# A change to a kernel

A Trainium2 kernel in raw Bass. Each change is traced through the code before it is run; then its result is given, and at the end why.

## The inputs

The reference program's inputs, by name, type and shape:

~~~text
x: float32 [12500, 64]
src: int32 [200000]
dst: int32 [200000]
edge_attr_32: float32 [200000, 32]
edge_weight: float32 [200000]
edge_weight_n2: float32 [200000]
L0_gnn_Wf1: float32 [160, 64]
L0_gnn_bf1: float32 [64]
L0_gnn_Ws1: float32 [160, 64]
L0_gnn_bs1: float32 [64]
L0_gnn_gw1: float32 [64]
L0_gnn_gb1: float32 [64]
L0_gnn_gm1: float32 [64]
L0_gnn_Wf2: float32 [160, 64]
L0_gnn_bf2: float32 [64]
L0_gnn_Ws2: float32 [160, 64]
L0_gnn_bs2: float32 [64]
L0_gnn_gw2: float32 [64]
L0_gnn_gb2: float32 [64]
L0_gnn_gm2: float32 [64]
L1_gnn_W: float32 [64, 64]
L1_gnn_b: float32 [64]
L1_gnn_deg_coeff: float32 [2]
L1_gnn_coeff_param: float32 [3]
L1_gnn_scale_param: float32 [1]
~~~

## The kernel

This version passes the check below. Parts that the changes do not touch are left out, as marked.

~~~python
from contextlib import ExitStack
import numpy as np
import concourse.bass as bass
from concourse import mybir
P = 128
N, E, D, DA = 12500, 200000, 64, 32
TILES = 4
COLS = TILES * P
NT = -(-N // P)
NP = NT * P
GROUPS = 2 * (-(-E // (4 * COLS)))
PAIRS = GROUPS // 2
NB = 4
TRIPS = GROUPS // NB
HALF = GROUPS * COLS
EP = 2 * HALF
SLOTS = 2 * TILES
CH = 7
CHUNKS = NT // CH
CP = CHUNKS // 2
CW = CH * D
SEARCH = 448
ACCS = 4
AHEAD = 1
RUNS = SLOTS // ACCS
AROWS = NP + P
PADS_FROM = (N - (P - 1) * NT) * D
ZW = AROWS // P * D // 2
ZI = 28 * D
CLEARS = EP // P * D // ZI
GATE_MIN = -44.0
EPS = 1e-5
SIM_EPS = 1e-8
SLOPE = 0.01
assert GROUPS % NB == 0 and NT % (2 * CH) == 0 and SEARCH * SEARCH == EP and RUNS == 2 and N > (P - 1) * NT
ALU = mybir.AluOpType
ACT = mybir.ActivationFunctionType
AX = mybir.AxisListType
# ... lines 39 to 41 left out
ds = bass.ds
class Steps:
    def __init__(self, engine, sem):
        self.engine, self.sem, self.total, self.k, self.at = engine, sem, 0, 0, 0
    def begin(self, trip=0, per=0):
        self.at, self.k = self.total + trip * per, 0
    def end(self, trips=1, per=None):
        assert per is None or per == self.k, (per, self.k)
        self.total += trips * self.k
        self.at, self.k = self.total, 0
    def then(self, instruction):
        self.k += 1
        instruction.then_inc(self.sem, 1)
        self.engine.wait_ge(self.sem, self.at + self.k)
def gnn(nc, x, dst_rows, dst_blocks, dst_prev, block_last, seam_dst, src_g, dst_e, adj_e, deg_e,
        attr_t, conv, W, b, deg_coeff, coeff_param, scale_param, out):
    with ExitStack() as ctx:
        def sb(name, shape, dt=F32):
            return ctx.enter_context(nc.sbuf_tensor(name, shape, dt))
        def psum(name, shape):
            return ctx.enter_context(nc.psum_tensor(name, shape, F32))
        def sem(name):
            return ctx.enter_context(nc.semaphore(name))
        def two(name):
            return [sem(f"{name}_{i}") for i in range(2)]
        def each(name):
            return [sem(f"{name}_{i}") for i in range(NB)]
        def dram(name, shape, dt=F32):
            return nc.dram_tensor(name, shape, dt).ap()
# ... lines 71 to 77 left out
        inj_groups = inj_d[0:EP].rearrange("(g p r) f -> g p (r f)", p=P, r=SLOTS)
        sums_groups = sums_d[0:EP].rearrange("(g p r) f -> g p (r f)", p=P, r=SLOTS)
        ahead_pairs = ahead_d.rearrange("(n p) f -> p n f", p=P)
        same_groups = same_d.rearrange("(g c) -> g c", c=COLS)
        ident = sb("ident", [P, P])
        ones = sb("ones", [P, P])
        before = sb("before", [P, P])
        zeros = sb("zeros", [P, ZW])
        node_id_i = sb("node_id_i", [P, NT + 1], I32)
        node_id = sb("node_id", [P, NT + 1])
        drop_i = sb("drop_i", [P, NT + 1], I32)
        drop = sb("drop", [P, NT + 1])
        w_dst = sb("w_dst", [P, 2, 2, P])
        w_src = sb("w_src", [P, 2, 2, P])
        w_attr = sb("w_attr", [2 * DA + 1, 2, 2, P])
        norm_w = sb("norm_w", [P, 2, 3, D])
        w_lin = sb("w_lin", [D + 1, D])
        coef_in = sb("coef_in", [P, 6])
# ... lines 96 to 102 left out
        H = sb("H", [P, NT * D])
        X = sb("X", [P, NT * D])
# ... lines 105 to 115 left out
        seam_row = sb("seam_row", [P, D])
        inj = sb("inj", [P, NB, SLOTS * D])
        same = sb("same", [P, NB, COLS], BF16)
        attr = sb("attr", [2 * DA + 1, NB, COLS])
        G = sb("G", [P, NB, SLOTS * D])
        xd_t = sb("xd_t", [P, 2, COLS])
        arena = sb("arena", [P, 16800])
        def carve():
            at = [0]
            def tile(*shape, dt=F32):
                n = int(np.prod(shape))
                view = arena[:, at[0]:at[0] + n]
                at[0] += n
                if dt != F32:
                    view = view.bitcast(dt)
                names = "abc"[:len(shape)]
                sizes = dict(zip(names[1:], shape[1:]))
                return view.rearrange(f"p ({' '.join(names)}) -> p {' '.join(names)}", **sizes) if len(shape) > 1 else view
            return tile
# ... lines 135 to 140 left out
        first, valid, row = tile(NT + 1), tile(NT), tile(NT)
# ... lines 142 to 145 left out
        xs_t = tile(2, COLS)
        gv = tile(2, 2, COLS)
        soft, msg = tile(COLS), tile(COLS)
        sum_t = tile(2, COLS)
        sums = tile(2, SLOTS * D)
# ... lines 151 to 157 left out
        earlier = tile(SLOTS, P)
# ... lines 159 to 164 left out
        ps_gv = psum("ps_gv", [P, 2, 2, COLS])
# ... lines 166 to 170 left out
        s_weights = sem("weights_loaded")
# ... lines 172 to 183 left out
        s_petick = sem("pe_waited")
# ... lines 185 to 222 left out
        s_ahead_in = two("ahead_loaded")
        s_load = each("group_loaded")
        s_attr = each("attr_loaded")
        s_gath = each("src_rows_gathered")
        s_injt = sem("inj_turned")
        s_scan = sem("dst_rows_carried")
        s_gt = sem("src_rows_turned")
        s_xs = sem("src_rows_copied")
        s_gates = sem("gates_ready")
        s_fold = sem("gates_clamped")
        s_soft = sem("softplus_ready")
        s_lns = sem("gates_activated")
        s_msg = sem("messages_ready")
# ... lines 236 to 258 left out
        def done(rnd, h, buf, back=0):
            return h * NB + (rnd * GROUPS + buf + 1 + NB - back)
        def cdone(rnd, h, buf, back=0):
            return h * 2 + (rnd * CHUNKS + buf + 1 + NB - back)
        def scattered(rnd, h):
            return h * (16 * CH) + 16 * CH * (rnd * CP + 1)
        def put_done(engine, rnd, h, buf):
            if rnd or not at_start(h):
                engine.wait_ge(s_scat[buf], scattered(rnd, h) - 16 * CH)
        def tabled(rnd, h, back=0):
            return h * 16 + 16 * (rnd * CP + 2 - back)
        def stored(rnd, h, buf, back=0):
            return h * (8 * NB) + 16 * (rnd * PAIRS + buf // 2 + 2 - back)
        def loaded(amount, layer, h):
            return h * amount + amount * (layer * TRIPS + 1)
        def slots_of(layer, buf):
            return SLOTS - (layer < AHEAD and buf % 2)
        def gathered(layer, h, buf):
            each_trip = 16 * slots_of(layer, buf)
            return h * each_trip + (16 * TRIPS * sum(slots_of(k, buf) for k in range(layer)) + each_trip)
        def added(h, buf, run):
            return h * (8 * SLOTS * NB) + 16 * (buf * SLOTS + run * ACCS) // 2
        def put_before(engine, h, buf):
            for half in range(2):
                if buf > 1 or not at_start(h):
                    engine.wait_ge(s_added[half], added(h, buf, 0) - 8 * SLOTS)
        def at_start(h):
            return isinstance(h, int) and h == 0
        def all_trips(engine, body, trips):
            body(0)
            with engine.Fori(1, trips) as i:
                body(i)
        def chunk(h, buf):
            return ds(h * (2 * CW) + buf * CW, CW)
        def ccols(h, buf):
            return ds(h * (2 * CH) + buf * CH, CH)
        halves = [slice(k * (NT // 2) * D, (k + 1) * (NT // 2) * D) for k in range(2)]
        def nodes(ap):
            return ap.rearrange("(p t) f -> p (t f)", p=P)
        def by_node(ap):
            return ap.rearrange("p (c f) -> p c f", f=D)
        def across(ap, n):
            return ap.unsqueeze(1).to_broadcast([P, n, ap.shape[1]])
        def along(ap, n):
            return ap.unsqueeze(2).to_broadcast([P, ap.shape[1], n])
        def turned(ap, j):
            return ap.rearrange("p (q j) -> p q j", j=TILES)[:, :, j]
        def pipeline(engine, *stages, steps=None, per=0, n=NB, trips=TRIPS, peel=0):
            def step(i, buf):
                for stage_, lag in stages:
                    h = i + (buf - lag) // n
                    if not isinstance(h, int) or 0 <= h < trips:
                        stage_(h, (buf - lag) % n)
            lags = [lag for _, lag in stages]
            head, tail = max(1, -(-max(lags) // n)) + peel, trips + min(0, *lags) // n
            if steps:
                steps.begin()
            for k in range(n * head):
                step(k // n, k % n)
            if steps:
                steps.end()
            with engine.Fori(head, tail) as i:
                if steps:
                    steps.begin(i - head, per)
                for buf in range(n):
                    step(i, buf)
            if steps:
                steps.end(tail - head, per)
                steps.begin()
            for k in range(n * tail, n * trips + max(lags)):
                step(k // n, k % n)
            if steps:
                steps.end()
        block = ctx.enter_context(nc.Block())
        @block.sync
        def _(sp):
            def load(out_, in_, s):
                sp.dma_start(out_, in_).then_inc(s, 16)
            load(src_idx[:], src_g, s_srcs)
            load(last_i, block_last.to_broadcast([P, SEARCH]), s_search)
# ... lines 339 to 349 left out
            with sp.Fori(0, CP) as i:
                for buf in range(2):
                    sp.wait_ge(s_ahead[buf], i * (16 * CH) + 16 * CH)
                    load(ahead_pairs[:, ccols(i, buf)], by_node(agg[:, buf]), s_ahead_st[buf])
            for buf in range(2):
                sp.wait_ge(s_ahead_st[buf], 16 * (CP + 1))
            sp.wait_ge(s_same_set, 1)
            load(same_d.rearrange("(p c) -> p c", p=P), same_all, s_same)
            sp.wait_ge(s_tiles, 1)
            for layer, (Wf, bf, Ws, bs, gw, gb, gm) in enumerate(conv):
                for k, (w, bias) in enumerate(((Wf, bf), (Ws, bs))):
                    for s in range(2):
                        o = slice(s * D, (s + 1) * D)
                        load(w_dst[o, layer, k, o], w[0:D, :], s_weights)
                        load(w_src[o, layer, k, o], w[D:2 * D, :], s_weights)
                        load(w_attr[s * DA:(s + 1) * DA, layer, k, o], w[2 * D:, :], s_weights)
                        load(w_attr[2 * DA:2 * DA + 1, layer, k, o], bias, s_weights)
                for k, v in enumerate((gw, gb, gm)):
                    load(norm_w[:, layer, k, :], v.to_broadcast([P, D]), s_weights)
            load(w_lin[0:D, :], W, s_weights)
            load(w_lin[D:D + 1, :], b, s_weights)
            sp.wait_ge(s_same, 16)
            for layer in range(3):
                for buf in range(2):
                    sp.wait_ge(s_scat[buf], scattered(layer, CP - 1))
                sp.wait_ge(s_sget, 16 * (layer + 1))
                load(inj_d[1:2, :], seam_get[0:1, :], s_sput)
                sp.wait_ge(s_sput, 16 * (layer + 1))
                def load_rows(h, buf):
                    g = h * NB + buf
                    sp.wait_ge(s_injt, done(layer, h, buf, NB))
                    load(inj[:, buf], inj_groups[ds(g, 1)].rearrange("a p c -> p (a c)"), s_load[buf])
                    sp.wait_ge(s_scan if layer == 2 else s_sumt, done(layer, h, buf, NB))
                    for half in range(2):
                        load(same[half * D:(half + 1) * D, buf],
                             same_groups[ds(g + half * GROUPS, 1), :].to_broadcast([D, COLS]), s_load[buf])
                def load_ahead(h, buf):
                    if buf % 2 and layer < AHEAD:
                        sp.wait_ge(s_gt, done(layer, h, buf, NB))
                        load(G[:, buf, (SLOTS - 1) * D:],
                             ahead_pairs[:, ds(h * (NB // 2) + buf // 2, 1)].rearrange("p a f -> p (a f)"),
                             s_ahead_in[buf // 2])
                def load_attr(h, buf):
                    sp.wait_ge(s_gates, done(layer, h, buf, NB))
                    load(attr[0:2 * DA, buf], attr_t[ds(h * NB + buf, 1)].rearrange("a k c -> k (a c)"), s_attr[buf])
                def store_sums(h, buf):
                    g = h * NB + buf
                    sp.wait_ge(s_sums, done(layer, h, buf))
                    load(sums_groups[ds(g, 1)].rearrange("a p c -> p (a c)"), sums[:, buf % 2], s_stored[buf % 2])
                for buf in range(2):
                    load_rows(0, buf)
                if layer == 2:
                    pipeline(sp, (load_rows, -2))
                    break
                load_attr(0, 0)
                pipeline(sp, (load_attr, -1), (load_rows, -2), (load_ahead, 0), (store_sums, 3))
                for buf in range(2):
                    sp.wait_ge(s_stored[buf], stored(layer, TRIPS - 1, 2))
                load(seam_row[:], sums_d[EP - 2:EP - 1, :].to_broadcast([P, D]), s_seam)
                table_out = nodes((h_d, wh_d)[layer])
                with sp.Fori(0, CP) as i:
                    for buf in range(2):
                        sp.wait_ge(s_stage, cdone(layer + 1, i, buf))
                        load(table_out[:, chunk(i, buf)], stage[:, buf], s_table[buf])
                if layer == 0:
                    sp.wait_ge(s_hcopy, cdone(0, CP - 1, 1))
                    load(H[P - 1:P, PADS_FROM:NT * D], zeros[0:1, 0:NT * D - PADS_FROM], s_pads)
            for half in range(2):
                sp.wait_ge(s_added[half], 8 * GROUPS * SLOTS)
            def load_sums(h, buf):
                sp.wait_ge(s_fused, cdone(0, h, buf, 2))
                for a in range(ACCS):
                    load(fin[:, buf, a], nodes(acc_d[a][0:NP])[:, chunk(h, buf)], s_fin[buf])
            def store_result(h, buf):
                sp.wait_ge(s_result, cdone(0, h, buf))
                load(nodes(out)[:, chunk(h, buf)], z[:, buf], s_out_st[buf])
            pipeline(sp, (load_sums, 0), (store_result, 2), n=2, trips=CP)
            for buf in range(2):
                sp.wait_ge(s_out_st[buf], 16 * (CP + 1))
        @block.gpsimd
        def _(pool):
# ... lines 431 to 440 left out
            def wait(s, value):
                pool.wait_ge(s, value)
                pool.sem_inc(s_ptick, 1)
            def src_of(g, k):
                return src_idx[:, g * SLOTS + k:g * SLOTS + k + 1]
            def gather(out_, table_in, index, s):
                pool.indirect_dma_start(out_, None, table_in, bass.IndirectOffsetOnAxis(ap=index, axis=0)).then_inc(s, 16)
            def gather_ahead(begin, end):
                for i in range(begin, end):
                    for buf in range(2):
                        wait(s_ahead_st[buf], i * 16 + 16)
                        for c in range(CH):
                            pair = (i * 2 + buf) * CH + c
                            gather(agg[:, buf, c * D:(c + 1) * D], x, src_of(2 * pair + 1, SLOTS - 1), s_ahead[buf])
# ... lines 455 to 458 left out
            def find_column(h, buf, c):
                if c == 0:
                    wait(s_bidx, cdone(0, h, buf))
                gather(block_rows[:, buf, c], dst_blocks, block_idx[:, buf, c:c + 1], s_rows[buf])
            def put_column(layer, h, buf, c):
                if c == 0:
                    wait(s_pnodes, cdone(layer, h, buf))
                    wait(s_stage, cdone(layer, h, buf))
                if layer == 0 and buf == 0 and c == 0 and at_start(h):
                    gather_ahead(CP // 2, CP)
                    for half in range(2):
                        pool.wait_ge(s_cleared[half], 8 * CLEARS)
                pool.indirect_dma_start(
                    inj_d, bass.IndirectOffsetOnAxis(ap=put_nodes[:, buf, c:c + 1], axis=0),
                    stage[:, buf, c * D:(c + 1) * D], None).then_inc(s_scat[buf], 16)
            for layer in range(3):
                stages = []
# ... lines 476 to 489 left out
                def gather_group(g, first=0, to=SLOTS):
                    h, buf = g // NB, g % NB
                    if first == 0:
                        wait(s_gt if layer < 2 else s_used, done(layer if layer < 2 else 0, h, buf, NB))
                    for k in range(first, to):
                        if layer < AHEAD and buf % 2 and k == SLOTS - 1:
                            continue
                        gather(G[:, buf, k * D:(k + 1) * D], table_in, src_of(g, k), s_gath[buf])
                def add_run(g, run):
                    h, buf = g // NB, g % NB
                    if run == 0:
                        wait(s_pidx, done(0, h, buf))
                        wait(s_put, done(0, h, buf))
                    for a in range(ACCS):
                        half = a // (ACCS // 2)
                        if a % (ACCS // 2) == 0 and (run or g):
                            wait(s_added[half], added(h, buf, run))
                        k = run * ACCS + a
                        pool.indirect_dma_start(
                            acc_d[a], bass.IndirectOffsetOnAxis(ap=put_idx[:, g % 2, k:k + 1], axis=0),
                            put[:, g % 2, k * D:(k + 1) * D], None, compute_op=ALU.add).then_inc(s_added[half], 16)
                if layer == 2:
                    pool.wait_ge(s_tables, 16 * 2 * ACCS)
# ... lines 513 to 533 left out
        @block.tensor
        def _(pe):
            pe.wait_ge(s_pool, 7)
            pe.wait_ge(s_weights, 16 * (2 * 19 + 2))
            def turn_inj(layer, h, buf):
                pe.wait_ge(s_load[buf], loaded(48, layer, h))
                pe.wait_ge(s_scan, done(layer, h, buf, 1))
                for j in range(TILES):
                    mm = pe.transpose(turned(ps_inj, j), inj[:, buf, j * P:(j + 1) * P], ident[:])
                mm.then_inc(s_injt, 1)
            for layer in range(2):
                def turn_rows(h, buf):
                    turn_inj(layer, h, buf)
                    pe.wait_ge(s_gath[buf], gathered(layer, h, buf))
                    if buf % 2 and layer < AHEAD:
                        pe.wait_ge(s_ahead_in[buf // 2], loaded(16, layer, h))
                    pe.wait_ge(s_xs, done(layer, h, buf, 1))
                    for j in range(TILES):
                        mm = pe.transpose(turned(ps_g, j), G[:, buf, j * P:(j + 1) * P], ident[:])
                    mm.then_inc(s_gt, 1)
                def products(h, buf):
                    pe.wait_ge(s_soft, done(layer, h, buf, 2))
                    pe.wait_ge(s_attr[buf], loaded(16, layer, h))
                    for k in range(2):
                        pe.matmul(ps_gv[:, buf % 2, k], w_attr[:, layer, k], attr[:, buf], start=True, stop=False)
                    pe.wait_ge(s_xs, done(layer, h, buf))
                    for k in range(2):
                        pe.matmul(ps_gv[:, buf % 2, k], w_src[:, layer, k], xs_t[:, buf % 2], start=False, stop=False)
                    pe.wait_ge(s_scan, done(layer, h, buf))
                    for k in range(2):
                        mm = pe.matmul(ps_gv[:, buf % 2, k], w_dst[:, layer, k], xd_t[:, buf % 2], start=False, stop=True)
                    mm.then_inc(s_gates, 1)
                def turn_sums(h, buf):
                    pe.wait_ge(s_sumt, done(layer, h, buf))
                    pe.wait_ge(s_sums, done(layer, h, buf, 1))
                    for j in range(TILES):
                        mm = pe.transpose(ps_out[:, j * P:(j + 1) * P], turned(sum_t[:, buf % 2], j), ident[:])
                    mm.then_inc(s_turned, 1)
                pipeline(pe, (turn_rows, 0), (products, 1), (turn_sums, 2))
                pe.wait_ge(s_part, 2 * layer + 1)
                pe.matmul(ps_out[:, 0:CW], ones[:], total[:], start=True, stop=True).then_inc(s_tot, 1)
                pe.wait_ge(s_part, 2 * layer + 2)
                pe.matmul(ps_out[:, 0:D], ones[:], stat[:, 2], start=True, stop=True).then_inc(s_tot, 1)
            with pe.Fori(0, CP) as i:
                for buf in range(2):
# ... lines 579 to 581 left out
                    for c in range(CH):
                        mm = pe.transpose(ps_gv[0:D, 0, c // TILES, c % TILES * P:(c % TILES + 1) * P],
                                          z[:, buf, c * D:(c + 1) * D], ident[:])
                    mm.then_inc(s_zt, 1)
                    pe.wait_ge(s_ztc, cdone(0, i, buf))
                    pe.wait_ge(s_whc, cdone(0, i, buf, 1))
                    for c in range(CH):
                        mm = pe.matmul(ps_out[:, c * D:(c + 1) * D], x2_t[:, buf, c * P:(c + 1) * P], w_lin[:],
                                       start=True, stop=True)
                    mm.then_inc(s_wh, 1)
            spread = ps_gv.rearrange("p b k (t e) -> p b (k t) e", e=P)
            def turn_src_dst(h, buf):
                turn_inj(2, h, buf)
                pe.wait_ge(s_srcf, done(0, h, buf))
                pe.wait_ge(s_equal, done(0, h, buf, 2))
                for k in range(SLOTS):
                    mm = pe.transpose(spread[:, buf % 2, k], src_f[:, buf % 2, k:k + 1].to_broadcast([P, P]), ident[:])
                mm.then_inc(s_srcb, 1)
                pe.wait_ge(s_scan, done(2, h, buf))
                pe.wait_ge(s_sq, done(0, h, buf, 1))
                for j in range(TILES):
                    mm = pe.transpose(ps_g[:, j * P:(j + 1) * P], turned(xd_t[:, buf % 2], j), ident[:])
                mm.then_inc(s_wt, 1)
            def combine(h, buf):
                pe.wait_ge(s_equal, done(0, h, buf))
                pe.wait_ge(s_wm, done(0, h, buf))
                pe.wait_ge(s_put, done(0, h, buf, 1))
                for k in range(SLOTS):
                    mm = pe.matmul(ps_out[:, k * D:(k + 1) * D], equal[:, buf % 2, k * P:(k + 1) * P],
                                   w_msg[:, buf % 2, k * D:(k + 1) * D], start=True, stop=True)
                mm.then_inc(s_comb, 1)
            pipeline(pe, (turn_src_dst, 0), (combine, 1))
        @block.scalar
        def _(act):
# ... lines 616 to 618 left out
            def clear_rows(i):
                for buf in range(2):
                    if not at_start(i):
                        act.wait_ge(s_cleared[buf], i * 16)
                    act.dma_start(inj_rows[:, ds(i * (2 * ZI) + buf * ZI, ZI)],
                                  zeros[:, 0:ZI]).then_inc(s_cleared[buf], 16)
# ... lines 625 to 628 left out
            def wait(s, value):
                act.wait_ge(s, value)
                act.sem_inc(s_atick, 1)
# ... lines 632 to 635 left out
            steps.then(nc.scalar.activation(coef[:, 3:4], coef[:, 3:4], ACT.Ln, bias=1.0))
            nc.scalar.activation(deg_tmp, deg_tmp, ACT.Ln, bias=1.0).then_inc(s_dega, 1)
            steps.end()
            act.wait_ge(s_setup, 1)
            for layer in range(2):
                def copy_rows(h, buf):
                    act.wait_ge(s_gt, done(layer, h, buf))
                    act.wait_ge(s_gates, done(layer, h, buf, 2))
                    nc.scalar.copy(xs_t[:, buf % 2], ps_g[:]).then_inc(s_xs, 1)
                def gates(h, buf):
                    act.wait_ge(s_gates, done(layer, h, buf))
                    act.wait_ge(s_msg, done(layer, h, buf, 2))
                    steps.then(nc.scalar.activation(gv[:, buf % 2, 1], ps_gv[:, buf % 2, 1], ACT.Abs))
                    act.wait_ge(s_fold, done(layer, h, buf))
                    both = gv[:, buf % 2].rearrange("p k c -> p (k c)")
                    steps.then(nc.scalar.activation(both, both, ACT.Exp, scale=-1.0))
                    steps.then(nc.scalar.activation(both, both, ACT.Ln, bias=1.0))
                    nc.scalar.activation(both[:, 0:COLS], both[:, 0:COLS], ACT.Exp, scale=-1.0).then_inc(s_lns, 1)
                def copy_sums(h, buf):
                    act.wait_ge(s_turned, done(layer, h, buf))
                    act.wait_ge(s_stored[buf % 2], stored(layer, h, buf, 1))
                    nc.scalar.copy(sums[:, buf % 2], ps_out[:]).then_inc(s_sums, 1)
                nc.scalar.preload_act_table_set("natural_log_exp_and_others")
                pipeline(act, (copy_rows, 0), (gates, 1), (copy_sums, 2), steps=steps, per=3 * NB)
                if layer == 0:
                    for a in range(ACCS):
                        rows_a = acc_d[a].rearrange("(p r) f -> p (r f)", p=P)
# ... lines 663 to 666 left out
                for half in range(2):
                    act.wait_ge(s_centred, 2 * layer + half + 1)
                    nc.scalar.activation(squares[:, halves[half]], H[:, halves[half]],
                                         ACT.Square).then_inc(s_squared, 1)
# ... lines 671 to 694 left out
            def dst_rows(h, buf):
                act.wait_ge(s_wt, done(0, h, buf))
                act.wait_ge(s_wm, done(0, h, buf, 2))
                nc.scalar.copy(wc[:, buf % 2], ps_g[:]).then_inc(s_wc, 1)
                act.wait_ge(s_n2, done(0, h, buf, 1))
                nc.scalar.activation(sq[:, 0:SLOTS * D], ps_g[:], ACT.Square)
            def copy_put(h, buf):
                act.wait_ge(s_comb, done(0, h, buf))
                put_before(act, h, buf)
                nc.scalar.copy(put[:, buf % 2], ps_out[:]).then_inc(s_put, 1)
            def src_squares(h, buf):
                act.wait_ge(s_gath[buf], gathered(2, h, buf))
                nc.scalar.activation(sq[:, SLOTS * D:], G[:, buf], ACT.Square).then_inc(s_sq, 1)
                act.wait_ge(s_n2, done(0, h, buf))
                nc.scalar.activation(dots[:, 3], dots[:, 3], ACT.Sqrt).then_inc(s_nn, 1)
# ... lines 710 to 715 left out
        def _(dve):
# ... lines 717 to 722 left out
            for pair in by_sp:
                for s in pair:
                    dve.sem_inc(s, 16)
            for t in (w_dst, w_src):
                v.memset(t[:], 0.0)
            v.memset(w_attr[:], 0.0).then_inc(s_tiles, 1)
            v.memset(ones[:], 1.0)
            v.memset(attr[2 * DA:2 * DA + 1], 1.0)
            v.memset(x2_t[D:D + 1], 1.0)
            steps.begin()
            then(v.memset(xd_t[:, 1, COLS - 1:COLS], 0.0))
# ... lines 734 to 740 left out
            def stage_idx(rnd, h, buf):
                put_done(dve, rnd, h, buf)
                v.tensor_scalar(put_nodes[:, buf], first_idx[:, ccols(h, buf)], 0.0, None,
                                ALU.add).then_inc(s_pnodes, 1)
            def find_blocks(at, buf, n):
                then(v.tensor_scalar(search[:, buf, 0, 0:n], node_id[:, at], 0.0, None, ALU.add))
                for c in range(n):
                    then(v.tensor_scalar(junk, last_f, search[:, buf, 0, c:c + 1], 0.0, ALU.is_lt, ALU.add,
                                         accum_out=search[:, buf, 1, c:c + 1]))
                then(v.tensor_scalar(search[:, buf, 2, 0:n], search[:, buf, 1, 0:n], float(SEARCH - 1), None, ALU.min))
                return v.tensor_scalar(block_idx[:, buf, 0:n], search[:, buf, 2, 0:n], 0.0, None, ALU.add)
            def find_edges(at, buf, n):
                for c in range(n):
                    then(v.tensor_scalar(junk, block_rows[:, buf, c], search[:, buf, 0, c:c + 1], 0.0, ALU.is_lt,
                                         ALU.add, accum_out=search[:, buf, 1, c:c + 1]))
                then(v.scalar_tensor_tensor(first[:, at], search[:, buf, 2, 0:n], float(SEARCH),
                                            search[:, buf, 1, 0:n], ALU.mult, ALU.add))
            def find_block(h, buf):
                find_blocks(ccols(h, buf), buf, CH).then_inc(s_bidx, 1)
            def find_edge(h, buf):
                dve.wait_ge(s_rows[buf], h * (16 * CH) + 16 * CH)
                find_edges(ccols(h, buf), buf, CH)
            def stage_x(h, buf):
# ... lines 764 to 774 left out
                stage_idx(0, h, buf)
                v.tensor_scalar(stage[:, buf], X[:, chunk(h, buf)], 1.0, None, ALU.mult).then_inc(s_stage, 1)
            steps.begin()
            end = slice(NT, NT + 1)
# ... lines 779 to 811 left out
            then(v.tensor_tensor(coef[:, 7:8], coef[:, 7:8], coef[:, 5:6], ALU.mult))
            then(v.tensor_scalar(coef[:, 8:11], coef[:, 0:3], coef[:, 7:8], None, ALU.mult))
            then(v.memset(sum_t[:, 1, COLS - 1:COLS], 0.0))
            dve.sem_inc(s_setup, 1)
            steps.end()
            def carry_dst(layer, h, buf):
                dve.wait_ge(s_injt, done(layer, h, buf))
                dve.wait_ge(s_load[buf], loaded(48, layer, h))
                if layer < 2:
                    dve.wait_ge(s_gates, done(layer, h, buf, 2))
                else:
                    dve.wait_ge(s_wt, done(0, h, buf, 2))
                dve.wait_ge(s_scan, done(layer, h, buf, 1))
                v.tensor_tensor_scan(xd_t[:, buf % 2], same[:, buf], ps_inj[:], xd_t[:, 1 - buf % 2, COLS - 1:COLS],
                                     ALU.mult, ALU.add).then_inc(s_scan, 1)
            def layer_norm(t, rnd, h, buf):
                m = small[:, buf]
                then(v.tensor_reduce(m[:, 0], by_node(t), AX.X, ALU.add))
                then(v.tensor_scalar(m[:, 1], m[:, 0], -1.0 / D, None, ALU.mult))
                then(v.tensor_tensor(t, by_node(t), along(m[:, 1], D), ALU.add))
                then(v.tensor_tensor(tmp[:], t, t, ALU.mult))
                then(v.tensor_reduce(m[:, 3], by_node(tmp[:]), AX.X, ALU.add))
                v.tensor_scalar(m[:, 2], m[:, 3], 1.0 / D, EPS, ALU.mult, ALU.add).then_inc(s_lnv, 1)
                dve.wait_ge(s_lnr, cdone(rnd, h, buf))
                then(v.reciprocal(m[:, 4], m[:, 2]))
                return v.tensor_tensor(t, by_node(t), along(m[:, 4], D), ALU.mult)
            for layer in range(2):
                def carry(h, buf):
                    carry_dst(layer, h, buf)
                def fold(h, buf):
                    dve.wait_ge(s_gates, done(layer, h, buf))
                    v.tensor_scalar(gv[:, buf % 2, 0], ps_gv[:, buf % 2, 0], GATE_MIN, None, ALU.max).then_inc(s_fold, 1)
                def messages(h, buf):
                    dve.wait_ge(s_lns, done(layer, h, buf))
                    v.scalar_tensor_tensor(soft, ps_gv[:, buf % 2, 1], 0.0, gv[:, buf % 2, 1], ALU.max,
                                           ALU.add).then_inc(s_soft, 1)
                    dve.wait_ge(s_soft, done(layer, h, buf))
                    v.tensor_tensor(msg, gv[:, buf % 2, 0], soft, ALU.mult).then_inc(s_msg, 1)
                    dve.wait_ge(s_msg, done(layer, h, buf))
                    dve.wait_ge(s_turned, done(layer, h, buf, 2))
                    dve.wait_ge(s_sumt, done(layer, h, buf, 1))
                    v.tensor_tensor_scan(sum_t[:, buf % 2], same[:, buf], msg, sum_t[:, 1 - buf % 2, COLS - 1:COLS],
                                         ALU.mult, ALU.add).then_inc(s_sumt, 1)
                pipeline(dve, (carry, 0), (messages, 2), (fold, 1))
                def stage_get(h, buf):
                    v.tensor_scalar(get_nodes[:, buf], last_idx[:, ccols(h, buf)], 0.0, None,
                                    ALU.add).then_inc(s_gnodes, 1)
                def add_sums(h, buf):
                    hc = H[:, chunk(h, buf)]
                    then(v.tensor_tensor(by_node(tmp[:]), along(seam[:, ccols(h, buf)], D),
                                         across(seam_row[:], CH), ALU.mult))
                    dve.wait_ge(s_agg[buf], h * (16 * CH) + 16 * CH * (layer * CP + 1))
                    then(v.tensor_tensor(hc, hc, agg[:, buf], ALU.add))
                    then(v.tensor_tensor(hc, hc, tmp[:], ALU.add))
                    then(v.tensor_tensor(total[:], total[:], hc, ALU.add))
# ... lines 867 to 986 left out
_OUT = (N, D)
def kernel(**inputs):
    import concourse.bacc as bacc
    from concourse.bass_utils import run_bass_kernel_spmd
    a = {k: np.asarray(w) for k, w in inputs.items()}
    def edges(w, fill):
        padded = np.full((EP,) + w.shape[1:], fill, w.dtype)
        padded[:E] = w
        return padded
    def by_slot(w):
        return np.ascontiguousarray(w.reshape(2, GROUPS, P, TILES).transpose(2, 1, 3, 0).reshape(P, -1))
    x = np.zeros((NP, D), a["x"].dtype)
    x[:N] = a["x"]
    src, dst = edges(a["src"], 0), edges(a["dst"], N)
    dst_prev = np.concatenate([np.full(1, -1, dst.dtype), dst[:-1]])
    dst_prev[HALF] = -1
    attr = edges(a["edge_attr_32"], 0).reshape(2, GROUPS, COLS, DA).transpose(1, 0, 3, 2)
    arrays = {
        "x": x, "dst_rows": dst.reshape(P, EP // P), "dst_blocks": dst.reshape(SEARCH, SEARCH),
        "dst_prev": dst_prev.reshape(P, EP // P), "block_last": dst.reshape(SEARCH, SEARCH)[:, -1].reshape(1, SEARCH),
        "seam_dst": dst[HALF:HALF + 1].reshape(1, 1), "src_g": by_slot(src),
        "dst_e": by_slot(dst),
        "adj_e": by_slot(edges(a["edge_weight"], 0)), "deg_e": by_slot(edges(a["edge_weight_n2"], 0)),
        "attr_t": attr.reshape(GROUPS, 2 * DA, COLS),
    }
    for layer in (1, 2):
        for name in ("Wf", "bf", "Ws", "bs", "gw", "gb", "gm"):
# ... lines 1014 to 1020 left out
    ap = {k: nc.dram_tensor(f"in_{k}", w.shape, mybir.dt.from_np(w.dtype), kind="ExternalInput").ap()
          for k, w in arrays.items()}
    out = nc.dram_tensor("out", [NP, D], F32, kind="ExternalOutput").ap()
# ... lines 1024 to 1030 left out
~~~

## The check

Each version is built for the chip and then run in the instruction-level simulator with its race detector on. The run must end, and the outputs must be finite and agree with the reference within bounds. A version can fail by a data race, a semaphore race, a deadlock, NaN or inf, wrong values, a read of memory that it has not written, or a refusal by the build. The simulator fills memory that was never written with NaN and refuses most reads of bytes that still belong to an earlier tile.

## Change 1, to the kernel above

~~~diff
--- before.py
+++ after.py
@@ -87,9 +87,11 @@
         node_id = sb("node_id", [P, NT + 1])
         drop_i = sb("drop_i", [P, NT + 1], I32)
         drop = sb("drop", [P, NT + 1])
-        w_dst = sb("w_dst", [P, 2, 2, P])
-        w_src = sb("w_src", [P, 2, 2, P])
-        w_attr = sb("w_attr", [2 * DA + 1, 2, 2, P])
+        w_dst = sb("w_dst", [P, 2, 2, D])
+        w_src = sb("w_src", [P, 2, 2, D])
+        w_attr = sb("w_attr", [P, 2, 2, 2, D])
+        bias = sb("bias", [P, 2, 2])
+        minus_bias = sb("minus_bias", [P, 2])
         norm_w = sb("norm_w", [P, 2, 3, D])
         w_lin = sb("w_lin", [D + 1, D])
         coef_in = sb("coef_in", [P, 6])
@@ -116,7 +118,7 @@
         seam_row = sb("seam_row", [P, D])
         inj = sb("inj", [P, NB, SLOTS * D])
         same = sb("same", [P, NB, COLS], BF16)
-        attr = sb("attr", [2 * DA + 1, NB, COLS])
+        attr = sb("attr", [P, NB, COLS])
         G = sb("G", [P, NB, SLOTS * D])
         xd_t = sb("xd_t", [P, 2, COLS])
         arena = sb("arena", [P, 16800])
@@ -223,6 +225,7 @@
         s_ahead_in = two("ahead_loaded")
         s_load = each("group_loaded")
         s_attr = each("attr_loaded")
+        s_flags = each("run_flags_loaded")
         s_gath = each("src_rows_gathered")
         s_injt = sem("inj_turned")
         s_scan = sem("dst_rows_carried")
@@ -357,13 +360,14 @@
             load(same_d.rearrange("(p c) -> p c", p=P), same_all, s_same)
             sp.wait_ge(s_tiles, 1)
             for layer, (Wf, bf, Ws, bs, gw, gb, gm) in enumerate(conv):
-                for k, (w, bias) in enumerate(((Wf, bf), (Ws, bs))):
+                for k, (w, b_row) in enumerate(((Wf, bf), (Ws, bs))):
                     for s in range(2):
                         o = slice(s * D, (s + 1) * D)
-                        load(w_dst[o, layer, k, o], w[0:D, :], s_weights)
-                        load(w_src[o, layer, k, o], w[D:2 * D, :], s_weights)
-                        load(w_attr[s * DA:(s + 1) * DA, layer, k, o], w[2 * D:, :], s_weights)
-                        load(w_attr[2 * DA:2 * DA + 1, layer, k, o], bias, s_weights)
+                        load(w_dst[o, layer, k], w[0:D, :], s_weights)
+                        load(w_src[o, layer, k], w[D:2 * D, :], s_weights)
+                        load(bias[o, layer, k:k + 1], b_row.rearrange("a f -> f a"), s_weights)
+                    for r in range(4):
+                        load(w_attr[r * DA:(r + 1) * DA, layer, k, r % 2], w[2 * D:, :], s_weights)
                 for k, v in enumerate((gw, gb, gm)):
                     load(norm_w[:, layer, k, :], v.to_broadcast([P, D]), s_weights)
             load(w_lin[0:D, :], W, s_weights)
@@ -376,33 +380,35 @@
                 load(inj_d[1:2, :], seam_get[0:1, :], s_sput)
                 sp.wait_ge(s_sput, 16 * (layer + 1))
                 def load_rows(h, buf):
-                    g = h * NB + buf
                     sp.wait_ge(s_injt, done(layer, h, buf, NB))
-                    load(inj[:, buf], inj_groups[ds(g, 1)].rearrange("a p c -> p (a c)"), s_load[buf])
+                    load(inj[:, buf], inj_groups[ds(h * NB + buf, 1)].rearrange("a p c -> p (a c)"), s_load[buf])
+                def load_flags(h, buf):
                     sp.wait_ge(s_scan if layer == 2 else s_sumt, done(layer, h, buf, NB))
                     for half in range(2):
                         load(same[half * D:(half + 1) * D, buf],
-                             same_groups[ds(g + half * GROUPS, 1), :].to_broadcast([D, COLS]), s_load[buf])
+                             same_groups[ds(h * NB + buf + half * GROUPS, 1), :].to_broadcast([D, COLS]), s_flags[buf])
                 def load_ahead(h, buf):
                     if buf % 2 and layer < AHEAD:
                         sp.wait_ge(s_gt, done(layer, h, buf, NB))
-                        load(G[:, buf, (SLOTS - 1) * D:],
+                        load(G[:, buf, (SLOTS - 2) * D:(SLOTS - 1) * D],
                              ahead_pairs[:, ds(h * (NB // 2) + buf // 2, 1)].rearrange("p a f -> p (a f)"),
                              s_ahead_in[buf // 2])
                 def load_attr(h, buf):
                     sp.wait_ge(s_gates, done(layer, h, buf, NB))
-                    load(attr[0:2 * DA, buf], attr_t[ds(h * NB + buf, 1)].rearrange("a k c -> k (a c)"), s_attr[buf])
+                    load(attr[:, buf], attr_t[ds(h * NB + buf, 1)].rearrange("a k c -> k (a c)"), s_attr[buf])
                 def store_sums(h, buf):
                     g = h * NB + buf
                     sp.wait_ge(s_sums, done(layer, h, buf))
                     load(sums_groups[ds(g, 1)].rearrange("a p c -> p (a c)"), sums[:, buf % 2], s_stored[buf % 2])
                 for buf in range(2):
                     load_rows(0, buf)
+                load_flags(0, 0)
                 if layer == 2:
-                    pipeline(sp, (load_rows, -2))
+                    pipeline(sp, (load_rows, -2), (load_flags, -1))
                     break
+                load_ahead(0, 1)
                 load_attr(0, 0)
-                pipeline(sp, (load_attr, -1), (load_rows, -2), (load_ahead, 0), (store_sums, 3))
+                pipeline(sp, (load_rows, -2), (load_ahead, -2), (load_attr, -1), (load_flags, -1), (store_sums, 4))
                 for buf in range(2):
                     sp.wait_ge(s_stored[buf], stored(layer, TRIPS - 1, 2))
                 load(seam_row[:], sums_d[EP - 2:EP - 1, :].to_broadcast([P, D]), s_seam)
@@ -494,7 +500,8 @@
                     for k in range(first, to):
                         if layer < AHEAD and buf % 2 and k == SLOTS - 1:
                             continue
-                        gather(G[:, buf, k * D:(k + 1) * D], table_in, src_of(g, k), s_gath[buf])
+                        at = k ^ 1 if layer < 2 else k
+                        gather(G[:, buf, at * D:(at + 1) * D], table_in, src_of(g, k), s_gath[buf])
                 def add_run(g, run):
                     h, buf = g // NB, g % NB
                     if run == 0:
@@ -534,9 +541,9 @@
         @block.tensor
         def _(pe):
             pe.wait_ge(s_pool, 7)
-            pe.wait_ge(s_weights, 16 * (2 * 19 + 2))
+            pe.wait_ge(s_weights, 16 * (2 * 23 + 2))
             def turn_inj(layer, h, buf):
-                pe.wait_ge(s_load[buf], loaded(48, layer, h))
+                pe.wait_ge(s_load[buf], loaded(16, layer, h))
                 pe.wait_ge(s_scan, done(layer, h, buf, 1))
                 for j in range(TILES):
                     mm = pe.transpose(turned(ps_inj, j), inj[:, buf, j * P:(j + 1) * P], ident[:])
@@ -551,25 +558,37 @@
                     for j in range(TILES):
                         mm = pe.transpose(turned(ps_g, j), G[:, buf, j * P:(j + 1) * P], ident[:])
                     mm.then_inc(s_gt, 1)
-                def products(h, buf):
+                def quarter(buf, k, rows, cols, w, moving, start, stop):
+                    top = slice(rows * D, (rows + 1) * D)
+                    return pe.matmul(ps_gv[cols * D:(cols + 1) * D, buf % 2, k], w[top], moving[top], start=start,
+                                     stop=stop)
+                def nodes_quarters(buf, k_of_rows, stop):
+                    for rows in range(2):
+                        k = k_of_rows[rows]
+                        for cols in range(2):
+                            w, moving = (w_dst, xd_t) if rows == cols else (w_src, xs_t)
+                            mm = quarter(buf, k, rows, cols, w[:, layer, k], moving[:, buf % 2], False, stop)
+                    return mm
+                def products_attr(h, buf):
                     pe.wait_ge(s_soft, done(layer, h, buf, 2))
                     pe.wait_ge(s_attr[buf], loaded(16, layer, h))
-                    for k in range(2):
-                        pe.matmul(ps_gv[:, buf % 2, k], w_attr[:, layer, k], attr[:, buf], start=True, stop=False)
+                    pe.sem_inc(s_petick, 1)
+                    for rows in range(2):
+                        for cols in range(2):
+                            quarter(buf, rows, rows, cols, w_attr[:, layer, rows, cols], attr[:, buf], True, False)
                     pe.wait_ge(s_xs, done(layer, h, buf))
-                    for k in range(2):
-                        pe.matmul(ps_gv[:, buf % 2, k], w_src[:, layer, k], xs_t[:, buf % 2], start=False, stop=False)
                     pe.wait_ge(s_scan, done(layer, h, buf))
-                    for k in range(2):
-                        mm = pe.matmul(ps_gv[:, buf % 2, k], w_dst[:, layer, k], xd_t[:, buf % 2], start=False, stop=True)
-                    mm.then_inc(s_gates, 1)
+                    pe.sem_inc(s_petick, 1)
+                    nodes_quarters(buf, (0, 1), False)
+                def products(h, buf):
+                    nodes_quarters(buf, (1, 0), True).then_inc(s_gates, 1)
                 def turn_sums(h, buf):
                     pe.wait_ge(s_sumt, done(layer, h, buf))
                     pe.wait_ge(s_sums, done(layer, h, buf, 1))
                     for j in range(TILES):
                         mm = pe.transpose(ps_out[:, j * P:(j + 1) * P], turned(sum_t[:, buf % 2], j), ident[:])
                     mm.then_inc(s_turned, 1)
-                pipeline(pe, (turn_rows, 0), (products, 1), (turn_sums, 2))
+                pipeline(pe, (turn_rows, 0), (products_attr, 1), (turn_sums, 3), (products, 1))
                 pe.wait_ge(s_part, 2 * layer + 1)
                 pe.matmul(ps_out[:, 0:CW], ones[:], total[:], start=True, stop=True).then_inc(s_tot, 1)
                 pe.wait_ge(s_part, 2 * layer + 2)
@@ -645,7 +664,8 @@
                 def gates(h, buf):
                     act.wait_ge(s_gates, done(layer, h, buf))
                     act.wait_ge(s_msg, done(layer, h, buf, 2))
-                    steps.then(nc.scalar.activation(gv[:, buf % 2, 1], ps_gv[:, buf % 2, 1], ACT.Abs))
+                    steps.then(nc.scalar.activation(gv[:, buf % 2, 1], ps_gv[:, buf % 2, 1], ACT.Abs,
+                                                    bias=bias[:, layer, 1:2]))
                     act.wait_ge(s_fold, done(layer, h, buf))
                     both = gv[:, buf % 2].rearrange("p k c -> p (k c)")
                     steps.then(nc.scalar.activation(both, both, ACT.Exp, scale=-1.0))
@@ -656,7 +676,7 @@
                     act.wait_ge(s_stored[buf % 2], stored(layer, h, buf, 1))
                     nc.scalar.copy(sums[:, buf % 2], ps_out[:]).then_inc(s_sums, 1)
                 nc.scalar.preload_act_table_set("natural_log_exp_and_others")
-                pipeline(act, (copy_rows, 0), (gates, 1), (copy_sums, 2), steps=steps, per=3 * NB)
+                pipeline(act, (copy_rows, 0), (copy_sums, 3), (gates, 1), steps=steps, per=3 * NB)
                 if layer == 0:
                     for a in range(ACCS):
                         rows_a = acc_d[a].rearrange("(p r) f -> p (r f)", p=P)
@@ -723,11 +743,8 @@
             for pair in by_sp:
                 for s in pair:
                     dve.sem_inc(s, 16)
-            for t in (w_dst, w_src):
-                v.memset(t[:], 0.0)
             v.memset(w_attr[:], 0.0).then_inc(s_tiles, 1)
             v.memset(ones[:], 1.0)
-            v.memset(attr[2 * DA:2 * DA + 1], 1.0)
             v.memset(x2_t[D:D + 1], 1.0)
             steps.begin()
             then(v.memset(xd_t[:, 1, COLS - 1:COLS], 0.0))
@@ -812,11 +829,13 @@
             then(v.tensor_tensor(coef[:, 7:8], coef[:, 7:8], coef[:, 5:6], ALU.mult))
             then(v.tensor_scalar(coef[:, 8:11], coef[:, 0:3], coef[:, 7:8], None, ALU.mult))
             then(v.memset(sum_t[:, 1, COLS - 1:COLS], 0.0))
+            dve.wait_ge(s_weights, 16 * (2 * 23 + 2))
+            then(v.tensor_scalar(minus_bias[:], bias[:, :, 1], -1.0, None, ALU.mult))
             dve.sem_inc(s_setup, 1)
             steps.end()
             def carry_dst(layer, h, buf):
                 dve.wait_ge(s_injt, done(layer, h, buf))
-                dve.wait_ge(s_load[buf], loaded(48, layer, h))
+                dve.wait_ge(s_flags[buf], loaded(32, layer, h))
                 if layer < 2:
                     dve.wait_ge(s_gates, done(layer, h, buf, 2))
                 else:
@@ -840,13 +859,15 @@
                     carry_dst(layer, h, buf)
                 def fold(h, buf):
                     dve.wait_ge(s_gates, done(layer, h, buf))
-                    v.tensor_scalar(gv[:, buf % 2, 0], ps_gv[:, buf % 2, 0], GATE_MIN, None, ALU.max).then_inc(s_fold, 1)
+                    v.tensor_scalar(gv[:, buf % 2, 0], ps_gv[:, buf % 2, 0], bias[:, layer, 0:1], GATE_MIN, ALU.add,
+                                    ALU.max).then_inc(s_fold, 1)
                 def messages(h, buf):
                     dve.wait_ge(s_lns, done(layer, h, buf))
-                    v.scalar_tensor_tensor(soft, ps_gv[:, buf % 2, 1], 0.0, gv[:, buf % 2, 1], ALU.max,
-                                           ALU.add).then_inc(s_soft, 1)
+                    v.scalar_tensor_tensor(soft, ps_gv[:, buf % 2, 1], minus_bias[:, layer:layer + 1], gv[:, buf % 2, 1],
+                                           ALU.max, ALU.add).then_inc(s_soft, 1)
                     dve.wait_ge(s_soft, done(layer, h, buf))
-                    v.tensor_tensor(msg, gv[:, buf % 2, 0], soft, ALU.mult).then_inc(s_msg, 1)
+                    v.scalar_tensor_tensor(msg, soft, bias[:, layer, 1:2], gv[:, buf % 2, 0], ALU.add,
+                                           ALU.mult).then_inc(s_msg, 1)
                     dve.wait_ge(s_msg, done(layer, h, buf))
                     dve.wait_ge(s_turned, done(layer, h, buf, 2))
                     dve.wait_ge(s_sumt, done(layer, h, buf, 1))
@@ -1000,14 +1021,14 @@
     src, dst = edges(a["src"], 0), edges(a["dst"], N)
     dst_prev = np.concatenate([np.full(1, -1, dst.dtype), dst[:-1]])
     dst_prev[HALF] = -1
-    attr = edges(a["edge_attr_32"], 0).reshape(2, GROUPS, COLS, DA).transpose(1, 0, 3, 2)
+    attr = edges(a["edge_attr_32"], 0).reshape(2, GROUPS, COLS, DA).transpose(1, 0, 3, 2).reshape(GROUPS, 2 * DA, COLS)
     arrays = {
         "x": x, "dst_rows": dst.reshape(P, EP // P), "dst_blocks": dst.reshape(SEARCH, SEARCH),
         "dst_prev": dst_prev.reshape(P, EP // P), "block_last": dst.reshape(SEARCH, SEARCH)[:, -1].reshape(1, SEARCH),
         "seam_dst": dst[HALF:HALF + 1].reshape(1, 1), "src_g": by_slot(src),
         "dst_e": by_slot(dst),
         "adj_e": by_slot(edges(a["edge_weight"], 0)), "deg_e": by_slot(edges(a["edge_weight_n2"], 0)),
-        "attr_t": attr.reshape(GROUPS, 2 * DA, COLS),
+        "attr_t": np.concatenate([attr, attr], 1),
     }
     for layer in (1, 2):
         for name in ("Wf", "bf", "Ws", "bs", "gw", "gb", "gm"):
~~~

### Trace

1. The hunks in order.
 - Tiles: `w_dst` and `w_src` shrink to `[P,2,2,D]`; `w_attr` becomes `[P,2,2,2,D]`; `bias` and `minus_bias` are new; `attr` grows to P partitions; four `s_flags` semaphores appear.
 - SP: weight loads are recounted. `load_flags` is split from `load_rows`; `load_ahead` moves to lag -2 and `store_sums` to lag 4.
 - Pool: gathers land at `k ^ 1` for layers 0 and 1.
 - PE: full products become 64x64 quarters, in `products_attr` and `products`; `turn_sums` moves to lag 3; `s_petick` gets increments.
 - ACT: Abs takes a bias; `copy_sums` moves to lag 3, before `gates`.
 - DVE: three memsets go, `minus_bias` is computed, the carry waits `s_flags`, and fold and messages add the bias.
 - Host: attributes are duplicated to 128 rows.

2. Weight count. Per layer and k: two s times three loads, plus four r loads, gives 10. Two k give 20, plus three norm rows 23. Two layers plus two `w_lin` loads match `16 * (2 * 23 + 2)` = 768.

3. Are all weight bytes written without the memsets? `w_dst[o, layer, k]` for both s covers 128 partitions and 64 columns, and `w_src` likewise. `w_attr` keeps its memset, and SP waits `s_tiles` before loading. `r % 2` puts W in slot 0 for partitions 0-31 and 64-95, and in slot 1 for 32-63 and 96-127; the rest stays zero. `bias[o, layer, k:k+1]` is [64,1] against `b_row` turned to [64,1], and both halves are filled.

4. Attributes. Host rows 0-31 are half 0, 32-63 half 1, then both again. `quarter(buf, rows, rows, cols, w_attr[:, layer, rows, cols], ...)` contracts 64 partitions; cols 0 selects half 0 by its nonzero weights and cols 1 selects half 1, for k = rows. The load fills all 128 rows of `attr`, so the removed ones-row has no reader.

5. Does a source row reach the right half? `by_slot` gives slot 2j+half. Swapping by `k ^ 1` places half 1 in the first 64 columns of each 128, so after the transpose `xs_t[0:64]` is half 1. For rows 0, cols 1 the code picks `w_src, xs_t`: half 1 into output half 1. Rows 1, cols 0 takes half 0. Equal rows and cols take `xd_t`, unswapped. The omitted slot 7 belongs at position 6, which is `(SLOTS - 2) * D:(SLOTS - 1) * D`. Layer 2 stays unswapped.

6. Formula. With raw r and bias b, Abs gives |r+b|; soft = max(r,-b)+ln(1+exp(-|r+b|)); adding b gives softplus(r+b). Fold gives max(r+b, -44). The operands are [P,1] scalars, one PSUM tensor per DVE instruction, and 4-byte types. These agree with the former result.

7. Who orders the bias reads? DVE waits `s_weights` for 768 before `minus_bias`; `then` waits on its completion; next comes `s_setup`, which ACT waits. Could that new wait close a cycle? SP reaches the weight loads after `s_ahead` and `s_same_set`. The second half of the ahead gathers needs `s_stage` of layer 0. No omitted text lies between `s_setup` and the layer loop except what is printed, so DVE's staging, within the omitted 779-811, precedes the new wait. The clears stand before `act.wait_ge(s_setup, 1)`. No cycle follows from printed lines.

8. Load counts. GROUPS = 196, TRIPS = 49. `s_load` gets 16 per group and `turn_inj` waits `loaded(16,...)`: 16, 32, ..., layer 1 first 800. `s_flags` gets 32 and DVE waits 32, 64, ..., layer 1 first 1600. SP issues group 0 flags before the pipeline and later ones at lag -1: step 0 gives group 1, the final group 195 comes at step 194. Ahead group 1 is explicit and 3 comes at step 1. The overwrite of `same` waits `s_sumt` of g-4, or `s_scan` in layer 2; both follow DVE's flags wait.

9. Deadlock at middle step i. SP waits injt(i-2), gt(i-2), gates(i-3), sumt(i-3), sums(i-4). PE's gates(i-3) in step i-2 first needs sumt(i-5) and sums(i-6). The latter ACT copy needs turned(i-6) and stored(i-8), issued by SP at step i-4. DVE's sumt(i-3) needs turned(i-5), from PE step i-2, and flags(i-1), issued at step i-2. ACT's gates(i-3) follows copy_sums(i-5), whose turned comes from PE step i-2 before `products`. All point backward. The last SP steps run to 4*49+3, storing group 195. ACT's `steps` count stays three per group, all in `gates`.

10. Reuse. `s_gates` now fires on the last quarter of `products`; copies into `xs_t`, `xd_t` and `attr` wait on it. PE reuses `ps_gv` only after soft of g-2, which follows fold and Abs of that group. `sum_t` waits turned(g-2). `s_petick` rises by 784 over both layers, and no printed line waits on it.

11. Accumulation flags. Each (buf, k) is one 512-fp32 bank. cols 0 and cols 1 lie in different quadrants, so the second start clears nothing of the first. The intervening transposes write `ps_out`, another tensor. The start flags fall only on the first write of each bank and half.

12. Do two row tiles meet in one bank? The Trainium skill's PSUM page says TensorE writes from different row tiles into one bank and quadrant can collide when concurrent. In `products_attr`, rows 0 write k 0 and rows 1 write k 1. `products` reverses this. In a middle step, `turn_sums` lies between, and its K=128 transposes occupy both row tiles.

13. The first trips differ. Step 1 runs turn_rows(1), products_attr(0), no turn_sums since (1-3)//4 = -1, then products(0). Step 2 does the same for group 1. There the last quarters of rows 1 into k 1 are followed directly by rows 0 into k 1, with no wait or full-height transpose. The tensor engine page says such tiles overlap but that matmuls start and end in order; an overlap of a few nanoseconds on the chip is possible. This correction to step 12 leaves two groups per layer exposed. Whether the race detector tells row tiles apart within one in-order engine is not shown by any printed line; values in queue order are correct.

14. Space. `w_dst` and `w_src` lose 1024 bytes per partition each and the bias tiles add 24, so SBUF shrinks.

15. Forecast. Counts, halves, formula and waits close. The riskiest access is the unseparated row-tile change in steps 1 and 2 of each layer, closed only by PE's program order; a PSUM conflict is the main alternative. A pass is somewhat more likely.

Verdict before the run: it passes the check (chance of passing: 60 in 100).

### Result

The version failed with a data race.

~~~text
PsumBankConflict: PSUM bank conflict (core 0): PE WRITE(ps_gv) and the earlier PE WRITE(ps_gv) both use PSUM bank 3, partitions 0-31, and nothing orders them: the earlier instruction is PE instruction #23 and engine PE is only synchronized with PE instructions through #8. PSUM collision: two Tensor Engine matmuls from different row tiles (stationary operands at SBUF partitions 64 and 0, tiling mode 64x64) write the same PSUM bank quadrant (partitions 0-63 and 0-63) without ordering. The PE array runs different row tiles of one tiling mode concurrently; on trn2 this is NRT error 1004 (PSUM_COLLISION) at 4 or more fp32 columns per matmul and silently wrong sums at 1-2 columns.
Prior Instruction I-24025 :  PE Matmult out=[dt.float32@ps_gv_set+512:[[2048, 64], [1, 512]]] in=[dt.float32@arena_set+1081472:[[16800, 64], [1, 512]], dt.float32@w_src_set+16448:[[256, 64], [1, 64]]] start_tensor_calc=False stop_tensor_calc=False tile_size=(64, 64) tile_position=(64, 0) 
Current Instruction I-24027 :  PE Matmult out=[dt.float32@ps_gv_set+512:[[2048, 64], [1, 512]]] in=[dt.float32@xd_t_set:[[1024, 64], [1, 512]], dt.float32@w_dst_set+64:[[256, 64], [1, 64]]] start_tensor_calc=False stop_tensor_calc=True tile_size=(64, 64) tile_position=(0, 0) 
~~~

## Trying a fix

Step 13 found it. I-24025 is `products_attr`, rows 1, cols 0, `w_src`; I-24027 is `products`, rows 0, cols 0, `w_dst`. Both write `ps_gv` bank 3, k 1. PE is synchronized through #8 only, not #23; a completion wait must join the two calls.

~~~diff
--- before.py
+++ after.py
@@ -233,4 +233,5 @@
         s_xs = sem("src_rows_copied")
         s_gates = sem("gates_ready")
+        s_rows_first = sem("first_row_tiles_done")
         s_fold = sem("gates_clamped")
         s_soft = sem("softplus_ready")
@@ -580,6 +581,7 @@
                     pe.wait_ge(s_scan, done(layer, h, buf))
                     pe.sem_inc(s_petick, 1)
-                    nodes_quarters(buf, (0, 1), False)
+                    nodes_quarters(buf, (0, 1), False).then_inc(s_rows_first, 1)
                 def products(h, buf):
+                    pe.wait_ge(s_rows_first, done(layer, h, buf, NB))
                     nodes_quarters(buf, (1, 0), True).then_inc(s_gates, 1)
                 def turn_sums(h, buf):
~~~

The last quarter of `products_attr` increments the new semaphore, and matmuls complete in order, so the wait covers both row tiles. `done(..., NB)` cancels the preset and gives 1 to 196, then 197 to 392. The next increment follows the wait on PE, and the awaited matmul always precedes it, so neither a semaphore race nor a deadlock arises. One more semaphore and a later fault hidden by this early stop are the remaining risks. Chance of passing: 80 in 100.

The patched version passed the check.

The run confirms that one counted completion wait between the two quarter passes satisfies the check; the patched version was not run on a chip. The patch cures the fault: the wait follows the last of the first quarters, so both row tiles have finished before either changes bank. It rules out overlap between the two passes in every group. Whether groups after the first two of a layer need it was not tested. No other printed place needs the same mend.

## Why change 1 failed

The PSUM page of the Trainium skill decides the case: different row tiles cannot write one bank and quadrant at the same time, the instruction set does not prevent it, and software must synchronize them. Such writes ended in error 1004 at 4 or more fp32 columns, and here there are 512. Before the change each product contracted 128 or 65 rows from partition 0, so no two row tiles met. The pair is open to that collision on a chip; not run there.

The trace in hindsight. Step 13 reached the exact pair and then let it go: "Whether the race detector tells row tiles apart within one in-order engine is not shown", and step 15 closed it "only by PE's program order". The PSUM page it leaned on in step 12 leaves that synchronization to software and reports the collision as measured, so program order was no answer. Step 13's "an overlap of a few nanoseconds" is also false: on the tensor engine page a few nanoseconds separate the starts of matmuls in different row tiles, which then run side by side for most of their length.

Step 13's count of two exposed groups holds, if exposed means that nothing lies between the two calls: `turn_sums` at lag 3 first runs at step 3, between the calls for group 2.

Step 12 treated intervening full-height transposes as separation. No run shows whether they suffice, since the patched version waits in every group; they are no completion wait.

Step 11, that the start flags fall only on the first write of each bank and half, holds, but it has no bearing on row tiles.

To carry over. When matmuls use more than one row tile, list for each PSUM bank and quadrant which row tiles write it. Wherever the row tile changes within one bank and quadrant, in one tiling mode, a wait, a new one or one already there, or an explicit drain must ensure that the earlier tile's writes have completed; PE issue order is not enough.
